# A change to a kernel

A Trainium2 kernel in raw Bass. Each change is traced through the code before it is run; then its result is given, and at the end why.

## The inputs

The reference program's inputs, by name, type and shape:

~~~text
x: float32 [64, 64, 256]
ctx_1024: float32 [64, 256, 256]
L0_xattn_ln_gamma: float32 [256]
L0_xattn_ln_beta: float32 [256]
L0_xattn_w_q: float32 [256, 1024]
L0_xattn_w_kv: float32 [256, 2048]
L0_xattn_w_out: float32 [1024, 256]
L0_xattn_b_out: float32 [256]
L0_xattn_gate: float32 [1]
L0_attn_w_qkv: float32 [256, 768]
L0_attn_w_out: float32 [256, 256]
L0_attn_b_out: float32 [256]
L0_attn_void_q: float32 [1, 16, 1, 16]
L0_attn_void_k: float32 [1, 16, 1, 16]
L0_attn_void_v: float32 [1, 16, 1, 16]
L0_attn_attention_trace: float32 [16, 1, 1]
L0_attn_temperature_factor: float32 [16, 1, 1]
L0_ffn_controller: float32 [256, 16, 4]
L0_ffn_f1: float32 [256, 16, 4, 64]
L0_ffn_f2: float32 [16, 4, 64, 256]
L0_ffn_bias: float32 [16, 4, 64]
L1_xattn_wq: float32 [256, 256]
L1_xattn_wk: float32 [256, 256]
L1_xattn_wv: float32 [256, 256]
L1_xattn_wo: float32 [256, 256]
L1_xattn_rel_bias: float32 [32, 16]
L1_attn_W_Iq: float32 [256, 128]
L1_attn_W_Ik: float32 [256, 128]
L1_attn_W_Iw: float32 [256, 4]
L1_attn_gate_bias: float32 [4]
L1_attn_head_bias: float32 [16]
L1_attn_W_q: float32 [256, 256]
L1_attn_W_k: float32 [256, 256]
L1_attn_W_v: float32 [256, 256]
L1_attn_W_gv: float32 [256, 256]
L1_attn_W_go: float32 [256, 256]
L1_attn_W_o: float32 [256, 256]
L1_attn_variance_ema: float32 []
L1_ffn_CB: float32 [256, 256]
L1_ffn_SCB: float32 [256]
L1_ffn_bias: float32 [256]
~~~

## The kernel

This version passes the check below. Parts that the changes do not touch are left out, as marked.

~~~python
import numpy as np
from contextlib import ExitStack
import concourse.bass as bass
from concourse import mybir
from concourse.alu_op_type import AluOpType as ALU
F32 = mybir.dt.float32
ACT = mybir.ActivationFunctionType
AX = mybir.AxisListType.X
P = 128
D = 256
DH = D // P
SQ = 64
SK = 256
BPR = P // SQ
KT = SK // P
CT = BPR * KT
H = 16
# ... lines 18 to 20 left out
HD = D // H
HS = 32
J = P // HS
T = H // J
EPS = 1e-5
IH = 4
SINK = 4
K_BASE, K_MIN = 128, 32
DROPS = SQ - K_MIN
BUCKETS, MAX_DISTANCE = 32, 128
# ... lines 31 to 39 stand in the diff
EP = EX // 2
F = 64
GR = P // NE
CR = 8
# ... lines 44 to 47 left out
    def __init__(self, sem, per, head, early=0):
        self.sem, self.per, self.head, self.early = sem, per, head, early
    def at(self, r, k):
        return r * self.per + (k + self.head + self.early)
def bc(ap, axis, n):
    v = ap.unsqueeze(axis)
    return v.to_broadcast([*v.shape[:axis], n, *v.shape[axis + 1:]])
def perceiver_kernel(nc, x, ctx, L0x, L0a, ffn, L1x, L1a, L1f, consts, out):
    B = x.shape[0]
    ROUNDS = B // BPR
# ... lines 58 to 64 left out
    with stack:
        def sb(name, shape, where=stack):
            return where.enter_context(nc.sbuf_tensor(name, [P, *shape], F32))
        def sem(name):
            return stack.enter_context(nc.semaphore(name))
# ... lines 70 to 75 left out
        pe_event, dve_event, act_event, pool_event = map(event_of, ("pe", "dve", "act", "pool"))
        dma_event = event_of("dma", 16)
        banks = stack.enter_context(nc.psum_tensor("banks", [P, 8, 512], F32))
# ... lines 79 to 91 left out
        wv3 = sb("wv3", [DH, D])
        wgv3 = sb("wgv3", [DH, D])
        wgo3 = sb("wgo3", [DH, D])
        wo3 = sb("wo3", [DH, D])
        gate_bias = sb("gate_bias", [IH])
        head_gate = sb("head_gate", [J, T])
        avg_inv = sb("avg_inv", [1])
        rope_cos = sb("rope_cos", [HD // 2])
# ... lines 100 to 105 stand in the diff
        A = lambda name, shape: sb(name, shape, a_mem)
        wq0 = A("wq0", [DH, INNER])
        wkv0 = A("wkv0", [DH, 2 * INNER])
# ... lines 109 to 165 left out
        C = lambda name, shape: sb(name, shape, c_mem)
# ... lines 167 to 176 left out
        cxnT = C("cxnT", [DH, P])
# ... lines 178 to 197 left out
        x3 = C("x3", [D])
        index_qk = C("index_qk", [2, P])
        rope = C("rope", [4, 2 * H, HD // 2])
# ... lines 201 to 221 stand in the diff
        o3 = C("o3", [D])
        o3n = C("o3n", [D])
        o3T = C("o3T", [DH, P])
# ... lines 225 to 235 left out
        c_setup = sem("c_setup")
# ... lines 237 to 250 left out
        head_right_moved = dve_event(sem("head_right_moved"), 2)
# ... lines 252 to 275 left out
        dev_ready = dve_event(sem("dev_ready"), 1)
        dev_squared = act_event(sem("dev_squared"), 1)
        qk_pad_ready = dve_event(sem("qk_pad_ready"), 1)
# ... lines 279 to 293 stand in the diff
        proj2_ps = banks[:, 4, D:2 * D]
        tail_bank = banks[:, 5, :]
        rel_ps = banks[0:H, 5, 0:SPAN]
        b_mem = ExitStack()
        stack.enter_context(b_mem)
        Bm = lambda name, shape: sb(name, shape, b_mem)
# ... lines 300 to 411 left out
        left, right = banks[:, 6, :], banks[:, 7, :]
# ... lines 413 to 433 left out
        def _(sp):
            for event in events["dma"]:
                sp.sem_inc(event.sem, event.head)
            def load(dst, src, event=consts_loaded, **how):
                sp.dma_start(dst, src, **how).then_inc(event, 16)
# ... lines 439 to 495 left out
            for dst, src in ((wv2, L1x["wv"]), (wo2, L1x["wo"]), (w_iw, L1a["W_Iw"]), (wv3, L1a["W_v"]), (wgv3, L1a["W_gv"]),
                             (wgo3, L1a["W_go"]), (wo3, L1a["W_o"])):
                load_c(dst[:, :, :], halves(src))
            for n, (wi, w) in enumerate(((L1a["W_Iq"], L1a["W_q"]), (L1a["W_Ik"], L1a["W_k"]))):
                load_c(w_index[:, :, n, :], halves(wi))
# ... lines 501 to 507 stand in the diff
            sp.wait_ge(rel_stored, 16)
            for q in range(SQ):
                for b in range(BPR):
# ... lines 511 to 528 left out
            sp.wait_ge(a_x_stored.sem, a_x_stored.at(ROUNDS, 0))
# ... lines 530 to 550 left out
            def chunk_b(c, first, ahead):
# ... lines 552 to 562 left out
                for i in range(CR):
                    rows = bass.ds(c * (CR * P) + i * P, P)
# ... lines 565 to 568 left out
                    sp.dma_start(xb_res[:, i % 2, :], x_after_a[rows, :]).then_inc(xb_again[i % 2].sem, 16)
# ... lines 570 to 574 left out
                sp.dma_start(x_after_b[rows, :], xb_out[:, (CR - 1) % 2, :]).then_inc(xb_stored[(CR - 1) % 2].sem, 16)
# ... lines 576 to 599 left out
            load_tokens_c(0)
            load(cb[:, :, :], halves(L1f["CB"]), cb_loaded)
            load(cb_scale[:, :], L1f["SCB"].partition_broadcast(P), cb_loaded)
# ... lines 603 to 612 stand in the diff
        @block.gpsimd
        def _(pool):
            for event in events["pool"]:
# ... lines 616 to 662 left out
        def _(pe):
# ... lines 664 to 667 left out
            def round_a(r, attend, ahead, context_ahead):
                filled = [0 if attend and ahead else -2]
                def fill(bank, make, back):
                    pe.wait_ge(fill_moved.sem, fill_moved.at(r + 1, filled[0] - back))
                    filled[0] += 1
                    make(bank).then_inc(fill_made.sem, 1)
                def transposes(src, n, base=0):
                    def make(bank):
                        for t in range(n):
                            last = pe.transpose(bank[:, t * P:(t + 1) * P], src[:, (base + t) * P:(base + t + 1) * P], ident[:, :])
                        return last
                    return make
                def products(parts):
                    def make(bank):
                        for cols, lhs, rhs in parts:
                            for h in range(DH):
                                last = pe.matmul(bank[:, cols], lhs(h), rhs(h), start=h == 0, stop=h == DH - 1)
                        return last
                    return make
                tile = lambda i: slice(i * P, (i + 1) * P)
                def context(n):
                    pe.wait_ge(a_ctx_loaded.sem, a_ctx_loaded.at(n, 16))
                    for h, bank in enumerate((left, right)):
                        def make(bank):
                            for t in range(CT):
                                last = pe.transpose(bank[:, tile(t)], c_in[:, t, tile(h)], ident[:, :])
                            return last
# ... lines 695 to 697 left out
                def keys(i):
# ... lines 699 to 708 left out
                def scores(i):
# ... lines 710 to 714 left out
                    for b in range(BPR):
                        for hh in range(2):
                            rows = slice(hh * D0, (hh + 1) * D0)
# ... lines 718 to 731 left out
                def outputs(i):
# ... lines 733 to 735 left out
                    for hh in range(2):
                        cols = slice((2 * i + hh) * D0, (2 * i + hh + 1) * D0)
# ... lines 738 to 743 left out
                def rows(half):
# ... lines 745 to 781 left out
                def own_scores():
                    pe.wait_ge(q1_moved.sem, q1_moved.at(r, 1))
                    pe.wait_ge(k1_moved.sem, k1_moved.at(r, 1))
                    for t in range(T):
                        for j in range(J):
                            rows = slice(HS * j, HS * (j + 1))
# ... lines 788 to 798 left out
                def own_outputs():
# ... lines 800 to 803 left out
                    for j in range(J):
                        for t in range(T):
                            rows = slice((t % 2) * SQ, (t % 2 + 1) * SQ)
# ... lines 807 to 940 left out
            def round_c(r, cross, own, ahead):
# ... lines 942 to 953 left out
                def fill(side, make, by="act"):
                    moved(side)
                    movers[side] = by
                    counts[side, by] += 1
                    make(sides[side][0]).then_inc(sides[side][1].sem, 1)
                def transposes(src, n, base=0):
                    def make(bank):
                        for t in range(n):
                            last = pe.transpose(bank[:, t * P:(t + 1) * P], src[:, (base + t) * P:(base + t + 1) * P], ident[:, :])
                        return last
                    return make
                def product(lhs, rhs, cols):
                    def make(bank):
                        for h in range(DH):
                            last = pe.matmul(bank[:, cols], lhs(h), rhs(h), start=h == 0, stop=h == DH - 1)
                        return last
                    return make
                def products(parts):
                    def make(bank):
                        for part in parts:
                            last = product(*part)(bank)
                        return last
                    return make
                def context(n):
                    pe.wait_ge(c_ctx_loaded.sem, c_ctx_loaded.at(n, 16))
                    for h, side in enumerate(("left", "right")):
                        def make(bank):
                            for t in range(CT):
                                last = pe.transpose(bank[:, t * P:(t + 1) * P], cc_in[:, t, h * P:(h + 1) * P], ident[:, :])
                            return last
# ... lines 984 to 987 left out
                def keys(t):
# ... lines 989 to 1005 left out
                def scores(t):
# ... lines 1007 to 1012 left out
                    for b in range(BPR):
                        for j in range(J):
                            rows = slice(HS * j, HS * (j + 1))
# ... lines 1016 to 1024 left out
                def outputs(t):
# ... lines 1026 to 1029 left out
                    for j in range(J):
                        cols = slice((J * t + j) * HD, (J * t + j + 1) * HD)
# ... lines 1032 to 1036 left out
                def rows():
# ... lines 1038 to 1055 left out
                def head_match():
# ... lines 1057 to 1059 left out
                    for b in range(BPR):
                        for j in range(J):
                            rows = slice(HS * j, HS * (j + 1))
                            toks = slice(b * SQ, (b + 1) * SQ)
                            last = pe.matmul(match_ps[toks, j, :], index_qk[rows, 0, toks], index_qk[rows, 1, toks],
                                             start=True, stop=True)
                    last.then_inc(match_made.sem, 1)
# ... lines 1067 to 1081 stand in the diff
                        fill("head_left", transposes(qk_pad[:, n].rearrange("p t j c -> p (t j c)"), T))
                    moved("head_left")
                    pe.wait_ge(match_read.sem, match_read.at(r + 1, 1))
                    for t in range(T):
                        for b in range(BPR):
                            for j in range(J):
                                rows = slice(HS * j, HS * (j + 1))
# ... lines 1089 to 1092 left out
                def own_probs():
                    pe.wait_ge(e3_ready.sem, e3_ready.at(r, 1))
                    for n in range(2):
                        fill("tail", transposes(e3[:, :, :, :].rearrange("p j t k -> p (j t k)"), 4, 4 * n))
                def own_outputs():
# ... lines 1098 to 1103 stand in the diff
                            for t in range(T):
                                rows = slice((t % 2) * SQ, (t % 2 + 1) * SQ)
# ... lines 1106 to 1112 stand in the diff
                    fill("tail", transposes(o3n, DH))
                def own_projection():
                    moved("tail")
                    fill("tail", product(lambda h: o3T[:, h, :], lambda h: wo3[:, h, :], slice(0, D)), "dve")
# ... lines 1117 to 1154 left out
                if cross:
                    head_match()
                if own:
# ... lines 1158 to 1168 stand in the diff
                    head_scores()
                for side, (_, _, movers_of, _) in sides.items():
                    for by, event in movers_of.items():
                        expected = event.per if (own if side == "tail" else cross) else 0
                        if side in ("left", "right") and cross and not ahead:
# ... lines 1174 to 1183 left out
        def _(act):
            for event in events["act"]:
                act.sem_inc(event.sem, event.head)
            def round_a(r, attend, ahead, context_ahead):
                filled = [0 if attend and ahead else -2]
                def move(bank, dst, cols=slice(0, 512), parts=None, **how):
                    filled[0] += 1
                    act.wait_ge(fill_made.sem, fill_made.at(r + 1, filled[0]))
                    src = bank[:, cols]
                    if parts:
                        src = src.rearrange("p (h n) -> p h n", h=parts)
                    act.activation(dst, src, ACT.Copy, **how).then_inc(fill_moved.sem, 1)
# ... lines 1196 to 1199 left out
                def keys(i):
# ... lines 1201 to 1216 left out
                def rows(half):
                    act.wait_ge(rows_made.sem, rows_made.at(r, half + 1))
# ... lines 1219 to 1275 left out
            act.activation(head_gate[:, :, :], head_gate[:, :, :], ACT.Exp, scale=-1.0).then_inc(c_head_exp, 1)
            act.activation(tanh_gate0[:, :], gate0[:, :], ACT.Tanh).then_inc(a_setup, 1)
# ... lines 1278 to 1283 left out
            act.wait_ge(fill_moved.sem, fill_moved.at(ROUNDS, -1))
            act.wait_ge(o1T_moved.sem, o1T_moved.at(ROUNDS, 0))
            act.nop().then_inc(phase_a_done, 1)
            act.wait_ge(phase_a_done, 4)
            def chunk_b(c):
# ... lines 1289 to 1302 left out
                for n in range(DH * 4):
                    h, q = n // 4, n % 4
                    act.wait_ge(interT_made.sem, interT_made.at(c, 2 * n + 1))
                    eight = slice(16 * q + 0, 16 * q + 8)
# ... lines 1307 to 1317 left out
            def round_c(r, cross, own, ahead):
# ... lines 1319 to 1329 left out
                def move(side, dst, cols=slice(0, 512), parts=None, func=ACT.Copy, skip=0, **how):
                    made(side, skip)
                    src = sides[side][0][:, cols]
                    if parts:
                        src = src.rearrange("p (h n) -> p h n", h=parts)
                    act.activation(dst, src, func, **how).then_inc(sides[side][2].sem, 1)
# ... lines 1336 to 1338 left out
                def keys(t):
# ... lines 1340 to 1357 left out
                def head_gates():
                    made("head_left")
                    act.wait_ge(o3_ready.sem, o3_ready.at(r + 1, 0))
                    act.activation(out_gate[:, D:], left[:, D:D + IH], ACT.Copy)
                    act.activation(out_gate[:, 0:D], left[:, 0:D], ACT.Tanh, scale=0.5).then_inc(head_left_moved.sem, 1)
                def head_match():
# ... lines 1364 to 1370 stand in the diff
                    act.wait_ge(s3_made.sem, s3_made.at(r + 1, 1))
                    act.wait_ge(o3_read.sem, o3_read.at(r + 1, 0))
                    for n in range(2):
                        last = act.activation(e3[:, 2 * n:2 * n + 2], s1_ps[:, 2 * n:2 * n + 2], ACT.Copy)
# ... lines 1375 to 1379 left out
                def own_exp():
                    act.wait_ge(e3_scaled.sem, e3_scaled.at(r, 1))
                    act.activation(e3[:, :, :, :], e3[:, :, :, :], ACT.Exp).then_inc(e3_ready.sem, 1)
# ... lines 1383 to 1407 left out
                if cross:
                    move("head_left", cxnT[:, :, :], two, DH)
                if own:
                    move("tail", o3T[:, :, :], two, DH)
                if cross:
# ... lines 1413 to 1419 stand in the diff
                if cross:
                    head_match()
# ... lines 1422 to 1434 left out
        def _(dve):
# ... lines 1436 to 1438 left out
            dve.tensor_scalar(head_gate[:, :, :], head_gate[:, :, :], LEAST, None, ALU.max).then_inc(c_head_clamped, 1)
            dve.wait_ge(a_weights_loaded, n_a_weights[0])
            setup = sem("a_dve_setup")
            dve.tensor_scalar(qscale[:, :], trace[:, :], -1.0, None, ALU.mult).then_inc(setup, 1)
# ... lines 1443 to 1445 left out
            dve.tensor_tensor(tfac[:, :], trace[:, :], tfac[:, :], ALU.mult).then_inc(setup, 1)
            dve.wait_ge(setup, 3)
            dve.tensor_scalar(tfac[:, :], tfac[:, :], 1.0, 1.0, ALU.add, ALU.max).then_inc(setup, 1)
            dve.wait_ge(setup, 4)
            dve.reciprocal(tfac[:, :], tfac[:, :]).then_inc(setup, 1)
            dve.wait_ge(setup, 5)
            dve.tensor_scalar(qscale[:, :], tfac[:, :], D ** -0.5, None, ALU.mult).then_inc(a_setup, 2)
            dve.wait_ge(a_setup, 3)
            def round_a(r, attend, ahead, context_ahead):
                steps, norms = {"cross": 0, "own": 0}, [0]
                def then(ins, who="cross"):
                    event, n = (dve_step, r + 1) if who == "cross" else (dve1_step, r)
                    steps[who] += 1
                    ins.then_inc(event.sem, 1)
                    dve.wait_ge(event.sem, event.at(n, steps[who]))
                quarters = lambda bank: bank.rearrange("p (h n) -> p h n", h=4)
                def variance(src):
# ... lines 1463 to 1465 left out
                    dve.tensor_scalar(var_eps[:, :], mean_var[:, 1:2], EPS, None, ALU.add).then_inc(var_ready.sem, 1)
# ... lines 1467 to 1470 left out
                def normal_x(part):
# ... lines 1472 to 1477 left out
                    elif part == 2:
                        normalized(yn[:, :])
                        then(dve.tensor_tensor(yn[:, :], yn[:, :], g0[:, :], ALU.mult))
                        dve.tensor_tensor(xn[:, :], yn[:, :], b0[:, :], ALU.add).then_inc(xn_ready.sem, 1)
# ... lines 1482 to 1493 left out
                def normal_rows(half):
                    eight = slice(8 * half, 8 * half + 8)
                    dve.wait_ge(probs_ready.sem, probs_ready.at(r, 4 * half + 4))
                    then(dve.reciprocal(row_inv[:, eight], row_sum[:, eight]), "own")
                    dve.wait_ge(o_made.sem, o_made.at(r, 4 * half + 4))
                    dve.tensor_tensor(o[:, 512 * half:512 * half + 512].rearrange("p (h c) -> p h c", c=D0),
                                      o_ps[:, 512 * half:512 * half + 512].rearrange("p (h c) -> p h c", c=D0),
                                      bc(row_inv[:, eight], 2, D0), ALU.mult).then_inc(o_ready.sem, 1)
# ... lines 1502 to 1513 left out
                def cross_result():
                    dve.wait_ge(proj_made.sem, proj_made.at(r, 1))
                    dve.tensor_tensor(y[:, :], proj_ps, bo0[:, :], ALU.add).then_inc(proj_read.sem, 1)
# ... lines 1517 to 1526 left out
                def own_norm():
# ... lines 1528 to 1530 left out
                    dve.tensor_scalar(var_eps1[:, :], mean_var1[:, 1:2], EPS, None, ALU.add).then_inc(var1_ready.sem, 1)
# ... lines 1532 to 1539 left out
                    then(dve.tensor_reduce(m1[:, :].rearrange("p (j t) -> p j t", j=J), s1_ps, AX, ALU.max), "own")
                    then(dve.tensor_tensor(m1[:, :], m1[:, :], void_ps, ALU.max), "own")
# ... lines 1542 to 1549 left out
                    then(dve.tensor_reduce(m1[:, :], e1_keys, AX, ALU.add), "own")
                    then(dve.tensor_tensor(m1[:, :], m1[:, :], e1_void, ALU.add), "own")
                    then(dve.reciprocal(m1[:, :], m1[:, :]), "own")
                    then(dve.tensor_tensor(per_head(o1[:, :]), per_head(void_v[:, :]), by_jt(e1_void), ALU.mult), "own")
# ... lines 1554 to 1588 left out
            dve.wait_ge(x_out_ready.sem, x_out_ready.at(ROUNDS, 0))
# ... lines 1590 to 1594 left out
            def chunk_b(c):
                steps = [0]
                def then(ins):
                    steps[0] += 1
                    ins.then_inc(b_step.sem, 1)
                    dve.wait_ge(b_step.sem, b_step.at(c, steps[0]))
                def norm(i):
# ... lines 1602 to 1606 left out
                    dve.tensor_scalar(b_var_eps[:, :], b_mean_var[:, 1:2], EPS, None, ALU.add).then_inc(b_var_ready.sem, 1)
                    dve.wait_ge(b_rstd_ready.sem, b_rstd_ready.at(c, i + 1))
                    dve.tensor_scalar(xnb[:, i, :], xb_in[:, i % 2, :], b_mean_var[:, 0:1], b_rstd[:, :],
                                      ALU.subtract, ALU.mult).then_inc(xnb_ready.sem, 1)
                    dve.wait_ge(xnb_ready.sem, xnb_ready.at(c, i + 1))
                def choose(i):
# ... lines 1613 to 1619 left out
                    dve.tensor_tensor(permT[0:EX, i % 2, :].rearrange("p (g t) -> p g t", t=NE), lg,
                                      bc(top[0:EX, :], 2, NE), ALU.is_equal).then_inc(permT_ready.sem, 1)
# ... lines 1622 to 1646 left out
                for q in range(4):
                    tile = innerT[:, 8 * q:8 * q + 8, :]
                    dve.wait_ge(inner_made.sem, inner_made.at(c, q + 1))
                    dve.tensor_tensor(tile, banks[:, q % 2, :].rearrange("p (n g) -> p n g", g=G),
                                      bc(expert_bias[:, 8 * q:8 * q + 8], 2, G), ALU.add).then_inc(inner_read.sem, 1)
                    dve.wait_ge(inner_read.sem, inner_read.at(c, q + 1))
                    for e in range(2):
                        half = slice(e * F, (e + 1) * F)
                        last = dve.tensor_scalar(diagonal[half, 8 * q:8 * q + 8, e, :], tile[half], 0.0, None, ALU.max)
                    last.then_inc(inner_ready.sem, 1)
                for n in range(DH * 4):
                    h, q = n // 4, n % 4
                    dve.wait_ge(interT_made.sem, interT_made.at(c, 2 * n + 2))
                    eight = slice(16 * q + 8, 16 * q + 16)
# ... lines 1661 to 1679 left out
            dve.wait_ge(c_head_exp, 1)
            dve.wait_ge(cb_loaded, 48)
            dve.wait_ge(c_weights_loaded, n_c_weights[0])
# ... lines 1683 to 1692 stand in the diff
                def then(ins, who="own"):
                    event, n = (c2_step, r + 1) if who == "cross" else (c_step, r)
                    steps[who] += 1
                    ins.then_inc(event.sem, 1)
                    dve.wait_ge(event.sem, event.at(n, steps[who]))
                def carry():
                    dve.tensor_copy(carrier[:, :], ident[:, 0:1])
                def normal_x(n):
# ... lines 1701 to 1708 left out
                    dve.tensor_scalar(var_eps2[:, :], mean_var2[:, 1:2], EPS, None, ALU.add).then_inc(var2_ready.sem, 1)
# ... lines 1710 to 1712 left out
                def biased(t):
                    dve.wait_ge(s2_made.sem, s2_made.at(r + 1, t + 1))
                    if t >= 2:
                        before = 5 if ahead else 3
                        dve.wait_ge(c_right_made.sem, c_right_made.at(r + 1, before + t - 2))
                    dve.tensor_copy(carrier2[:, t:t + 1], ident[:, 0:1])
                    for j in range(J):
                        last = dve.tensor_tensor_reduce(probs2[:, t % 2, j, :], s2_ps[:, j, :], rel[:, J * t + j, :], -1.0, FAR,
                                                        ALU.add, ALU.min, neg_max2[:, t, j:j + 1])
                    last.then_inc(s2_read.sem, 1)
                def cross_result():
# ... lines 1724 to 1726 left out
                    dve.tensor_tensor(o2[:, :].rearrange("p (h c) -> p h c", h=H), o2_ps.rearrange("p (h c) -> p h c", h=H),
                                      bc(row_sum2[:, :, :].rearrange("p t j -> p (t j)"), 2, HD), ALU.mult).then_inc(o2_ready.sem, 1)
                def cross_x3():
                    dve.wait_ge(proj2_made.sem, proj2_made.at(r + 1, 1))
                    dve.wait_ge(x3_copied.sem, x3_copied.at(r + 1, 0))
                    dve.tensor_tensor(x3[:, :], proj2_ps, cx_res[:, :], ALU.add).then_inc(x3_ready.sem, 1)
                    dve.wait_ge(x3_ready.sem, x3_ready.at(r + 1, 1))
                flat = lambda a: a[:, :, :, :].rearrange("p j t s -> p (j t) s")
                flat2 = lambda a: a[:, :, :].rearrange("p j t -> p (j t)")
                def norm(dst, src, var, rstd, ready, n, who):
# ... lines 1737 to 1739 left out
                    dve.tensor_scalar(c_var_eps[:, :], c_mean_var[:, 1:2], EPS, None, ALU.add).then_inc(var.sem, 1)
                    dve.wait_ge(rstd.sem, rstd.at(n, 1))
                    dve.tensor_scalar(dst, src, c_mean_var[:, 0:1], c_rstd[:, :], ALU.subtract, ALU.mult).then_inc(ready.sem, 1)
                def head_rope():
# ... lines 1744 to 1749 left out
                    dve.tensor_tensor(rope[:, 3], pairs[:, 1], table(rope_cos), ALU.mult).then_inc(head_right_moved.sem, 1)
                    dve.wait_ge(head_right_moved.sem, head_right_moved.at(r + 1, 1))
                    padded = qk_pad[:, :, :, :, :].rearrange("p n t j c -> p (n t j) c")
                    dve.tensor_tensor(padded[:, :, 0:HD // 2], rope[:, 0], rope[:, 1], ALU.subtract)
                    dve.tensor_tensor(padded[:, :, HD // 2:HD], rope[:, 2], rope[:, 3], ALU.add).then_inc(qk_pad_ready.sem, 1)
                def head_index():
                    dve.wait_ge(match_made.sem, match_made.at(r + 1, 1))
                    dve.tensor_tensor(match, match_ps, bc(gate_bias[:, :], 2, SQ), ALU.add).then_inc(match_read.sem, 1)
                    dve.wait_ge(match_read.sem, match_read.at(r + 1, 1))
                    dve.wait_ge(head_left_moved.sem, head_left_moved.at(r + 1, 3))
                    dve.tensor_scalar(match, match, LEAST, None, ALU.max)
                    dve.tensor_scalar(weight, out_gate[:, D:], LEAST, None, ALU.max).then_inc(weight_ready.sem, 1)
                    dve.tensor_scalar(out_gate[:, 0:D], out_gate[:, 0:D], 0.5, 0.5, ALU.mult, ALU.add)
                    dve.wait_ge(match_exp.sem, match_exp.at(r + 1, 1))
                    then(dve.tensor_scalar(match_w[:, :], match_w[:, :], 1.0, None, ALU.add), "cross")
# ... lines 1765 to 1803 stand in the diff
                def own_sums():
                    dve.wait_ge(e3_ready.sem, e3_ready.at(r, 1))
                    then(dve.tensor_reduce(m3[:, :], flat(e3), AX, ALU.add))
                    then(dve.reciprocal(m3[:, :], m3[:, :]))
                def own_outputs():
# ... lines 1809 to 1815 left out
                    dve.tensor_tensor(o3n[:, :], o3[:, :], out_gate[:, 0:D], ALU.mult).then_inc(o3_ready.sem, 1)
                def own_x4():
                    dve.wait_ge(tail_made.sem, tail_made.at(r, 4))
                    dve.wait_ge(x3_copied.sem, x3_copied.at(r, 1))
                    dve.tensor_tensor(x4[:, :], tail_bank[:, 0:D], x3_own[:, :], ALU.add).then_inc(tail_dve_moved.sem, 1)
# ... lines 1821 to 1823 left out
                def own_result():
                    dve.wait_ge(tail_made.sem, tail_made.at(r, 6))
                    dve.tensor_tensor(y4[:, :], tail_bank[:, 0:D], cb_scale[:, :], ALU.mult).then_inc(tail_dve_moved.sem, 1)
                    dve.wait_ge(tail_dve_moved.sem, tail_dve_moved.at(r, 2))
                    dve.wait_ge(c_x_stored.sem, c_x_stored.at(r, 0))
# ... lines 1829 to 1845 stand in the diff
                    own_sums()
                if cross:
                    cross_x3()
# ... lines 1849 to 1857 left out
                if cross:
                    head_index()
                    head_values()
# ... lines 1861 to 1867 stand in the diff
            round_c(ROUNDS - 2, True, True, False)
            round_c(ROUNDS - 1, False, True, False)
# ... lines 1870 to 1878 left out
def buckets():
    distance = np.arange(SPAN) - (SQ - 1)
    half = BUCKETS // 2
# ... lines 1882 to 1886 left out
def angles():
# ... lines 1888 to 1892 left out
    scale = np.float32(1.0) + np.float32(31.0) * ramp
    token = (np.arange(P) % SQ).astype(np.float32)
    freqs = token[:, None] / scale[None] * inv_freq[None]
    return np.concatenate([freqs, freqs], axis=-1)[:, ::2].astype(np.float32)
# ... lines 1897 to 1899 left out
def shape_constants():
    rows = np.arange(P)
    query, keys = (rows % SQ)[:, None], np.arange(SQ)[None]
    return {
        "ident": np.eye(P, dtype=np.float32),
        "tie": np.linspace(0.0, 1e-6, NE, dtype=np.float32),
        "bucket_of_distance": (np.arange(BUCKETS)[:, None] == buckets()[None]).astype(np.float32),
# ... lines 1907 to 1914 stand in the diff
    import concourse.bacc as bacc
    from concourse.bass_utils import run_bass_kernel_spmd
# ... lines 1917 to 1929 left out
~~~

## The check

Each version is built for the chip and then run in the instruction-level simulator with its race detector on. The run must end, and the outputs must be finite and agree with the reference within bounds. A version can fail by a data race, a semaphore race, a deadlock, NaN or inf, wrong values, a read of memory that it has not written, or a refusal by the build. The simulator fills memory that was never written with NaN and refuses most reads of bytes that still belong to an earlier tile.

## Change 1, to the kernel above

~~~diff
--- before.py
+++ after.py
@@ -31,9 +31,11 @@
 SPAN = SQ + SK
 LEAST = -88.0
 FAR = 3.0e38
-TINY = float(np.finfo(np.float32).tiny)
-DROPPED = -4.0
-BARRED_BELOW = -3.5
+RAISE = 2.0 ** 64
+LEAST_IMP = 2.0 ** -62
+NOT_ZERO = 2.0 ** -90
+DROPPED = -(2.0 ** 70)
+STEEP = 2.0 ** 100
 NE = 16
 ES = 4
 EX = NE * ES
@@ -100,6 +102,10 @@
         rope_sin = sb("rope_sin", [HD // 2])
         causal = sb("causal", [SQ])
         excluded = sb("excluded", [SQ])
+        barred = sb("barred", [SQ])
+        n_barred = sb("n_barred", [1])
+        var_gate = sb("var_gate", [J, T])
+        neg_floor = sb("neg_floor", [J, T])
         drop_below = sb("drop_below", [DROPS])
         a_mem = ExitStack()
         stack.enter_context(a_mem)
@@ -201,21 +207,32 @@
         qk_pad = C("qk_pad", [2, T, J, HS])
         qk3T = C("qk3T", [2, T, P])
         out_gate = C("out_gate", [D + IH])
-        v_gate = C("v_gate", [BPR, D])
-        v3 = C("v3", [BPR, D])
+        v_gate = C("v_gate", [D])
+        v3 = C("v3", [D])
+        v3_across = C("v3_across", [D])
         match_w = C("match_w", [IH * SQ + IH])
         match = match_w[:, 0:IH * SQ].rearrange("p (h s) -> p h s", h=IH)
         weight = match_w[:, IH * SQ:]
         carrier = C("carrier", [1])
         carrier2 = C("carrier2", [T])
-        imp = C("imp", [J, T, SQ])
-        dev = C("dev", [J, T, SQ])
-        mean3 = C("mean3", [J, T])
+        restart = C("restart", [H, SQ])
+        mean3 = C("mean3", [IH])
+        dev = C("dev", [IH, SQ])
+        var3 = C("var3", [IH])
         keep_n = C("keep_n", [J, T])
-        no_drop = C("no_drop", [H, DROPS])
-        z = C("z", [H, SQ])
-        low8 = C("low8", [H, 8])
-        barred = C("barred", [J, T, SQ])
+        live = C("live", [J, T, DROPS])
+        z = C("z", [IH, SQ])
+        z_barred = C("z_barred", [IH, SQ])
+        low = C("low", [IH, DROPS])
+        low_live = C("low_live", [J, T, DROPS])
+        last_low = C("last_low", [J, T])
+        ties = C("ties", [J, T, DROPS])
+        n_ties = C("n_ties", [J, T])
+        room = C("room", [J, T])
+        floored = C("floored", [J, T])
+        above = C("above", [J, T, SQ])
+        tied = C("tied", [H, SQ])
+        order = C("order", [H, SQ])
         m3 = C("m3", [H])
         e3 = C("e3", [J, T, SQ])
         p3T = C("p3T", [H // 2, P])
@@ -279,15 +296,17 @@
         s3_made = pe_event(sem("s3_made"), 1)
         s3_moved = act_event(sem("s3_moved"), 1)
         barred_added = dve_event(sem("barred_added"), 1)
+        restart_set = sem("restart_set")
+        v3_crossed = dma_event(sem("v3_crossed"), 32)
         e3_scaled = dve_event(sem("e3_scaled"), 1)
         e3_ready = act_event(sem("e3_ready"), 1)
         o3_made = pe_event(sem("o3_made"), 1)
         o3_read = dve_event(sem("o3_read"), 2)
         o3_ready = dve_event(sem("o3_ready"), 1)
         c_out_ready = dve_event(sem("c_out_ready"), 1)
-        c_step = dve_event(sem("c_step"), 25)
+        c_step = dve_event(sem("c_step"), 30)
         x2_step = dve_event(sem("x2_step"), 2)
-        c2_step = dve_event(sem("c2_step"), 11)
+        c2_step = dve_event(sem("c2_step"), 12)
         s2_ps = banks[:, 0:J, 0:SK]
         match_ps = banks[:, 0:J, SK:SK + SQ]
         o2_ps = banks[:, 4, 0:D]
@@ -501,7 +520,7 @@
                 load_c(w_qk3[:, :, n, :], halves(w))
             load_c(gate_bias[:, :], L1a["gate_bias"].partition_broadcast(P))
             for dst, name in ((rope_cos, "rope_cos"), (rope_sin, "rope_sin"), (causal, "causal"), (excluded, "excluded"),
-                              (drop_below, "drop_below")):
+                              (barred, "barred"), (n_barred, "n_barred"), (drop_below, "drop_below")):
                 load_c(dst[:, :], consts[name])
             sp.wait_ge(rel_moved, 1)
             sp.dma_start(rel_dram, rel_row_sb).then_inc(rel_stored, 16)
@@ -603,10 +622,17 @@
             load(cb_bias[:, :], L1f["bias"].partition_broadcast(P), cb_loaded)
             load_c_context(1)
             load_c_x(1)
+            def cross_values_c(r):
+                sp.wait_ge(head_right_moved.sem, head_right_moved.at(r, 2))
+                for b in range(BPR):
+                    sp.dma_start(v3_across[(1 - b) * SQ:(2 - b) * SQ, :], v3[b * SQ:(b + 1) * SQ, :]).then_inc(v3_crossed.sem, 16)
+            cross_values_c(0)
             with sp.Fori(0, ROUNDS - 2) as r:
                 load_c_context(r + 2)
                 load_c_x(r + 2)
+                cross_values_c(r + 1)
                 store_c(r)
+            cross_values_c(ROUNDS - 1)
             store_c(ROUNDS - 2)
             store_c(ROUNDS - 1)
             sp.wait_ge(c_x_stored.sem, c_x_stored.at(ROUNDS, 0))
@@ -1067,15 +1093,8 @@
                 def head_gates():
                     fill("head_left", products([(lambda h: cxnT[:, h, :], lambda h: wgo3[:, h, :], slice(0, D)),
                                                 (lambda h: cxnT[:, h, :], lambda h: w_iw[:, h, :], slice(D, D + IH))]))
-                def twice(w):
-                    def make(bank):
-                        for half in range(2):
-                            for b in range(BPR):
-                                for h in range(DH):
-                                    last = pe.matmul(bank[half * SQ:(half + 1) * SQ, b * D:(b + 1) * D],
-                                                     cxnT[:, h, b * SQ:(b + 1) * SQ], w[:, h, :], start=h == 0, stop=h == DH - 1)
-                        return last
-                    return make
+                def head_values(w):
+                    return product(lambda h: cxnT[:, h, :], lambda h: w[:, h, :], slice(0, D))
                 def head_scores():
                     pe.wait_ge(qk_pad_ready.sem, qk_pad_ready.at(r + 1, 1))
                     for n in range(2):
@@ -1098,6 +1117,7 @@
                     moved("tail")
                     if cross:
                         pe.wait_ge(s2_read.sem, s2_read.at(r + 1, T))
+                    pe.wait_ge(v3_crossed.sem, v3_crossed.at(r, 32))
                     pe.nop().then_inc(quads_opened, 1)
                     for j in range(J):
                         for b in range(BPR):
@@ -1106,7 +1126,7 @@
                                 cols = slice((J * t + j) * HD, (J * t + j + 1) * HD)
                                 toks = own_rows_of(b)
                                 last = pe.matmul(o1_ps[toks, t % 2, cols], p3T[rows, 2 * j + t // 2, toks],
-                                                 v3[rows, b, cols], start=True, stop=True)
+                                                 (v3 if t % 2 == b else v3_across)[rows, cols], start=True, stop=True)
                     last.then_inc(o3_made.sem, 1)
                 def own_rows():
                     pe.wait_ge(o3_ready.sem, o3_ready.at(r, 1))
@@ -1158,11 +1178,11 @@
                     own_projection()
                 if cross:
                     head_gates()
-                    fill("head_left", twice(wgv3))
+                    fill("head_left", head_values(wgv3))
                 if own:
                     own_x4()
                 if cross:
-                    fill("head_right", twice(wv3), "dve")
+                    fill("head_right", head_values(wv3), "dve")
                 if own:
                     own_linear()
                 if cross:
@@ -1364,7 +1384,7 @@
                     act.wait_ge(weight_ready.sem, weight_ready.at(r + 1, 1))
                     act.activation(match_w[:, :], match_w[:, :], ACT.Exp, scale=-1.0).then_inc(match_exp.sem, 1)
                     act.wait_ge(dev_ready.sem, dev_ready.at(r + 1, 1))
-                    act.activation(dev[:, :, :, :], dev[:, :, :, :], ACT.Square).then_inc(dev_squared.sem, 1)
+                    act.activation(dev[:, :, :], dev[:, :, :], ACT.Square).then_inc(dev_squared.sem, 1)
                 def head_scores():
                     move("head_left", qk3T[:, 0], parts=T, scale=HD ** -0.5)
                     move("head_left", qk3T[:, 1], parts=T)
@@ -1413,7 +1433,7 @@
                     move("head_left", index_qk[:, :, :], slice(0, 2 * P), 2)
                 if cross:
                     head_gates()
-                    move("head_left", v_gate[:, :, :], parts=BPR, func=ACT.Tanh, scale=0.5)
+                    move("head_left", v_gate[:, :], slice(0, D), func=ACT.Tanh, scale=0.5)
                 if own:
                     move("tail", xn4T[:, :, :], two, DH, skip=1)
                     counts["tail"] += 1
@@ -1683,10 +1703,20 @@
             dve.tensor_scalar(head_gate[:, :, :], head_gate[:, :, :], 1.0, None, ALU.add).then_inc(c_setup, 1)
             dve.tensor_scalar(avg_inv[:, :], avg_inv[:, :], 1e-6, None, ALU.max).then_inc(c_setup, 1)
             dve.tensor_scalar(cb_scale[:, :], cb_scale[:, :], 1.0 / 127.0, None, ALU.mult).then_inc(c_setup, 1)
+            dve.memset(restart[:, :, :], 1.0).then_inc(restart_set, 1)
+            dve.wait_ge(restart_set, 1)
+            dve.memset(restart[:, :, 0:1], 0.0).then_inc(restart_set, 1)
             dve.wait_ge(c_setup, 3)
-            dve.reciprocal(head_gate[:, :, :], head_gate[:, :, :]).then_inc(c_setup, 1)
+            dve.tensor_scalar(neg_floor[:, :, :], head_gate[:, :, :], -LEAST_IMP, None, ALU.mult).then_inc(c_setup, 1)
             dve.reciprocal(avg_inv[:, :], avg_inv[:, :]).then_inc(c_setup, 1)
             dve.wait_ge(c_setup, 5)
+            dve.reciprocal(head_gate[:, :, :], head_gate[:, :, :]).then_inc(c_setup, 1)
+            dve.wait_ge(c_setup, 6)
+            dve.tensor_tensor(var_gate[:, :, :], head_gate[:, :, :], head_gate[:, :, :], ALU.mult).then_inc(c_setup, 1)
+            dve.wait_ge(c_setup, 7)
+            dve.tensor_scalar(var_gate[:, :, :], var_gate[:, :, :], K_BASE / SQ, avg_inv[:, :], ALU.mult, ALU.mult).then_inc(c_setup, 1)
+            dve.wait_ge(c_setup, 8)
+            dve.wait_ge(restart_set, 2)
             dve.wait_ge(c_pads_zeroed, 1)
             def round_c(r, cross, own, ahead):
                 steps, own_norms = {"cross": 0, "own": 0}, [0]
@@ -1765,39 +1795,56 @@
                     then(dve.reciprocal(match_w[:, :], match_w[:, :]), "cross")
                     then(dve.tensor_tensor(match, match, bc(weight, 2, SQ), ALU.mult), "cross")
                     then(dve.tensor_tensor(match, match, bc(causal[:, :], 1, IH), ALU.mult), "cross")
-                    then(dve.tensor_tensor(imp[:, :, :, :], bc(match, 1, J), bc(head_gate[:, :, :], 3, SQ), ALU.mult), "cross")
-                    then(dve.tensor_reduce(flat2(mean3), flat(imp), AX, ALU.add), "cross")
-                    then(dve.tensor_scalar(mean3[:, :, :], mean3[:, :, :], 1.0 / SQ, None, ALU.mult), "cross")
-                    dve.tensor_tensor(flat(dev), flat(imp), bc(flat2(mean3), 2, SQ), ALU.subtract).then_inc(dev_ready.sem, 1)
+                    then(dve.tensor_reduce(mean3[:, :], match, AX, ALU.add), "cross")
+                    then(dve.tensor_scalar(mean3[:, :], mean3[:, :], 1.0 / SQ, None, ALU.mult), "cross")
+                    dve.tensor_tensor(dev[:, :, :], match, bc(mean3[:, :], 2, SQ), ALU.subtract).then_inc(dev_ready.sem, 1)
+                    for dst, start in ((z, excluded), (z_barred, barred)):
+                        then(dve.scalar_tensor_tensor(dst[:, :, :], match[:, :, ::-1], RAISE, bc(start[:, :], 1, IH), ALU.mult,
+                                                      ALU.subtract, reverse1=True), "cross")
                 def head_values():
                     dve.wait_ge(head_left_moved.sem, head_left_moved.at(r + 1, 4))
-                    then(dve.tensor_scalar(v_gate[:, :, :], v_gate[:, :, :], 0.5, 0.5, ALU.mult, ALU.add), "cross")
+                    then(dve.tensor_scalar(v_gate[:, :], v_gate[:, :], 0.5, 0.5, ALU.mult, ALU.add), "cross")
                     dve.wait_ge(head_right_made.sem, head_right_made.at(r + 1, 2))
-                    dve.tensor_tensor(v3[:, :, :], right.rearrange("p (b n) -> p b n", b=BPR), v_gate[:, :, :], ALU.mult)\
-                       .then_inc(head_right_moved.sem, 1)
+                    dve.tensor_tensor(v3[:, :], right[:, 0:D], v_gate[:, :], ALU.mult).then_inc(head_right_moved.sem, 1)
                 def own_keep():
                     dve.wait_ge(dev_squared.sem, dev_squared.at(r, 1))
-                    then(dve.tensor_reduce(flat2(keep_n), flat(dev), AX, ALU.add))
-                    then(dve.tensor_scalar(keep_n[:, :, :], keep_n[:, :, :], K_BASE / SQ, avg_inv[:, :], ALU.mult, ALU.mult))
-                    then(dve.tensor_scalar(keep_n[:, :, :], keep_n[:, :, :], float(K_MIN), None, ALU.max))
-                    then(dve.tensor_tensor(no_drop[:, :, :], bc(flat2(keep_n), 2, DROPS), bc(drop_below[:, :], 1, H), ALU.is_ge))
-                    then(dve.tensor_scalar(no_drop[:, :, :], no_drop[:, :, :], -100.0, None, ALU.mult))
-                    then(dve.scalar_tensor_tensor(z[:, :, :], flat(imp)[:, :, ::-1], TINY, bc(excluded[:, :], 1, H), ALU.max,
-                                                  ALU.subtract, reverse1=True))
-                def own_drop(n):
+                    then(dve.tensor_reduce(var3[:, :], dev[:, :, :], AX, ALU.add))
+                    then(dve.tensor_tensor(keep_n[:, :, :], bc(var3[:, :], 1, J), var_gate[:, :, :], ALU.mult))
+                    then(dve.tensor_tensor(flat(live), bc(drop_below[:, :], 1, H), bc(flat2(keep_n), 2, DROPS), ALU.is_gt))
+                def own_lowest(n):
+                    eight = slice(8 * n, 8 * n + 8)
                     carry()
-                    for h in range(H):
-                        last = dve.max(low8[:, h, :], z[:, h, :])
+                    for t in range(IH):
+                        last = dve.max(low[:, t, eight], z[:, t, :])
                     then(last)
-                    then(dve.tensor_tensor(low8[:, :, :], low8[:, :, :], no_drop[:, :, 8 * n:8 * n + 8], ALU.add))
-                    carry()
-                    for h in range(H):
-                        last = dve.match_replace(z[:, h, :], low8[:, h, :], z[:, h, :], DROPPED)
-                    then(last)
+                    if n < DROPS // 8 - 1:
+                        carry()
+                        for t in range(IH):
+                            last = dve.match_replace(z[:, t, :], low[:, t, eight], z[:, t, :], DROPPED)
+                        then(last)
+                def own_last_low():
+                    then(dve.tensor_tensor(low_live[:, :, :, :], bc(low[:, :, :], 1, J), bc(neg_floor[:, :, :], 3, DROPS), ALU.min))
+                    then(dve.tensor_tensor(flat(low_live), flat(low_live), flat(live), ALU.mult))
+                    then(dve.tensor_reduce(flat2(last_low), flat(low_live), AX, ALU.min))
+                    then(dve.tensor_tensor(flat(ties), flat(low_live), bc(flat2(last_low), 2, DROPS), ALU.is_equal))
+                    dve.tensor_reduce(flat2(n_ties), flat(ties), AX, ALU.add)
+                    then(dve.tensor_tensor(room[:, :, :], neg_floor[:, :, :], last_low[:, :, :], ALU.subtract))
+                    then(dve.scalar_tensor_tensor(room[:, :, :], room[:, :, :], -1.0, room[:, :, :], ALU.mult, ALU.max))
+                    then(dve.tensor_scalar(floored[:, :, :], room[:, :, :], 0.0, n_barred[:, :], ALU.is_equal, ALU.mult))
+                    then(dve.scalar_tensor_tensor(n_ties[:, :, :], floored[:, :, :], 0.5, n_ties[:, :, :], ALU.add, ALU.add))
+                def own_above():
+                    then(dve.tensor_tensor(above[:, :, :, :], bc(z_barred[:, :, :], 1, J), bc(last_low[:, :, :], 3, SQ), ALU.subtract))
+                    then(dve.tensor_tensor(flat(above), flat(above), bc(flat2(room), 2, SQ), ALU.min))
+                    then(dve.tensor_scalar(tied[:, :, :], flat(above), 0.0, None, ALU.is_equal))
+                    then(dve.tensor_tensor(tied[:, :, 0], tied[:, :, 0], flat2(n_ties), ALU.subtract))
+                def own_order():
+                    line = lambda a: a[:, :, :].rearrange("p h s -> p (h s)")
+                    then(dve.tensor_tensor_scan(line(order), line(restart), line(tied), 0.0, ALU.mult, ALU.add))
+                    then(dve.scalar_tensor_tensor(flat(above), flat(above), STEEP, order[:, :, :], ALU.mult, ALU.subtract))
                 def own_barred():
-                    then(dve.tensor_scalar(flat(barred), z[:, :, ::-1], BARRED_BELOW, -1e30, ALU.is_le, ALU.mult))
                     dve.wait_ge(s3_moved.sem, s3_moved.at(r, 1))
-                    dve.tensor_tensor(e3[:, :, :, :], e3[:, :, :, :], barred[:, :, :, :], ALU.add).then_inc(barred_added.sem, 1)
+                    dve.scalar_tensor_tensor(flat(e3), flat(above)[:, :, ::-1], -1e30, flat(e3), ALU.mult, ALU.min)\
+                       .then_inc(barred_added.sem, 1)
                     dve.wait_ge(barred_added.sem, barred_added.at(r, 1))
                     then(dve.tensor_reduce(m3[:, :], flat(e3), AX, ALU.max))
                     dve.tensor_tensor(flat(e3), flat(e3), bc(m3[:, :], 2, SQ), ALU.subtract).then_inc(e3_scaled.sem, 1)
@@ -1829,17 +1876,28 @@
                     dve.tensor_tensor(cx_out[:, :], y4[:, :], x4[:, :], ALU.add).then_inc(c_out_ready.sem, 1)
                 if cross and not own:
                     normal_x(0)
+                topk = (own_keep, lambda: own_lowest(0), lambda: own_lowest(1), lambda: own_lowest(2), lambda: own_lowest(3),
+                        own_last_low, own_above, own_order, own_barred)
                 if own:
-                    own_keep()
-                for t in range(T):
-                    if own and t < T - 1:
-                        own_drop(t)
-                    if cross:
-                        biased(t)
+                    for step in topk[:3]:
+                        step()
+                if cross:
+                    biased(0)
                 if own:
-                    own_drop(T - 1)
+                    for step in topk[3:5]:
+                        step()
+                if cross:
+                    biased(1)
                 if own:
-                    own_barred()
+                    for step in topk[5:7]:
+                        step()
+                if cross:
+                    biased(2)
+                if own:
+                    for step in topk[7:]:
+                        step()
+                if cross:
+                    biased(3)
                 if cross:
                     cross_result()
                 if own:
@@ -1861,7 +1919,6 @@
                 if own:
                     own_result()
                 assert steps == {"cross": c2_step.per * cross, "own": c_step.per * own}, steps
-            assert DROPS // 8 == T
             round_c(-1, True, False, True)
             with nc.Fori(0, ROUNDS - 2, engines=(mybir.EngineType.DVE,), head_slot={mybir.EngineType.DVE: 0}) as r:
                 round_c(r, True, True, True)
@@ -1907,8 +1964,10 @@
         "rope_cos": np.cos(angles()).astype(np.float32),
         "rope_sin": np.sin(angles()).astype(np.float32),
         "causal": (keys <= query).astype(np.float32),
-        "excluded": np.where(keys > query, -6.0, np.where(keys < SINK, -2.0, 0.0))[:, ::-1].astype(np.float32),
-        "drop_below": (query + 1 - np.arange(DROPS)[None]).astype(np.float32),
+        "excluded": np.where(keys > query, -6 * RAISE, np.where(keys < SINK, -2 * RAISE, -NOT_ZERO))[:, ::-1].astype(np.float32),
+        "barred": np.where(keys > query, 2.0 ** 80, np.where(keys < SINK, -2 * RAISE, -NOT_ZERO))[:, ::-1].astype(np.float32),
+        "n_barred": (SQ - 1 - query).astype(np.float32),
+        "drop_below": np.where(query + 1 - np.arange(DROPS)[None] > K_MIN, query + 1 - np.arange(DROPS)[None], -1).astype(np.float32),
         "own_group": (rows[:, None] // NE == np.arange(GR)[None]).astype(np.float32),
     }
 def kernel(**inputs):
~~~

### Trace

1. Hunks in order.
 - Constants: RAISE 2^64, LEAST_IMP 2^-62, NOT_ZERO 2^-90, DROPPED -2^70, STEEP 2^100.
 - Persistent tiles `barred`, `n_barred`, `var_gate`, `neg_floor`.
 - C tiles: `v_gate` and `v3` halved, `v3_across` added; `imp`, `no_drop`, `low8` and the C tile `barred` removed; `restart`, `low`, `low_live`, `ties`, `above`, `tied`, `order` and others added.
 - Semaphores `restart_set` and `v3_crossed`; `c_step` 25 to 30, `c2_step` 11 to 12.
 - SP: two constant loads, and `cross_values_c`.
 - PE: `twice` becomes `head_values`; a wait and an rhs choice in `own_outputs`.
 - ACT: shapes of `dev` and `v_gate`.
 - DVE: setup, `head_index`, `head_values`, the drop logic, the place of `biased(t)`.
 - Host constants.

2. Space. The C tiles change by about +6.4 KB per partition and the persistent ones by 388 bytes. The other tiles are left out, so no total can be formed. The semaphore total cannot be formed either.

3. Values layout. `product` puts all 128 tokens in rows and D columns in the bank. ACT reads `slice(0, D)`; DVE reads `right[:, 0:D]`. Both match. Batch b lies at partitions 64b to 64b+63 of `v3`. The DMA for b=0 fills `v3_across[64:128]` from `v3[0:64]`, and b=1 fills `v3_across[0:64]`, so every byte is written. In `own_outputs`, rows begin at 64(t%2). With t%2 == b, `v3[rows]` is batch b. With t=1, b=0, `v3_across[64:128]` holds batch 0. All four cases are right.

4. Is `v3_across` ordered against PE? `cross_values_c(0)` waits for `head_right_moved.at(0, 2)`, raised by DVE in round_c(-1). In trip r, `cross_values_c(r + 1)` waits for the increment made in round_c(r). That DVE write waits for `head_right_made.at(r + 1, 2)`, and PE makes that fill after `own_outputs` of round r. The Trainium skill's TensorE page says matmuls start and complete in program order, so the old `v3` and `v3_across` have been read. The other way, PE waits `v3_crossed.at(r, 32)`, both DMAs at 16 each, before reading.

5. Can DVE overwrite `v3` under the DMA? The next write needs a later PE fill, and PE passed `v3_crossed.at(r, 32)` before making it. This closes. The same wait precedes the issue of the next pair of DMAs, so increments of two rounds never mix in one wait. The last pair, `cross_values_c(ROUNDS - 1)`, serves the final round and follows round_c(ROUNDS - 2).

6. Can SP hang? In trip r the new wait follows both loads for r+2 and precedes `store_c(r)`. DVE reaches `head_values` before `own_result`, so the new wait is met sooner than the output that the store needs. The store of r-1 was issued a trip earlier. No cycle appears.

7. Setup counts. `c_setup` goes to 3; `neg_floor` and the `avg_inv` reciprocal make 5; the gate reciprocal 6; the two `var_gate` steps 7 and 8. Each in-place change follows a wait, and `neg_floor` reads `head_gate` before its reciprocal. `restart` is set to 1, waited for, then column 0 is cleared; `restart_set` 2 is awaited. The memset follows `cb_loaded` 48, whose DMAs follow the phase C token load on SP; the waits before that load are left out.

8. Step totals. Cross: `head_index` had six `then` and one in `head_values`; now eight and one. It replaces `imp` by `z` and `z_barred`, net +1, so 12. Own: formerly 6 + 12 + 2 + 2 = 22 of 25, leaving 3. Now keep 3, lowest 4 + 3, last_low 8, above 4, order 2, barred 1, sums 2: 27, plus 3 gives 30. The assert holds.

9. `n_ties` is reduced with no increment. Is its later read ordered? Three `then` waits on later DVE instructions stand before the `n_ties` update. The Trainium skill describes the VectorE queue as strict FIFO, so these waits on later DVE instructions cover the earlier reduce, and this closes. `z`, `z_barred` and `dev` for r+1 are written in `head_index`, after `own_above` and `own_keep` of r on the same queue with waits between.

10. Reordered `biased(t)`. `own_barred` now stands before `biased(3)` and waits for `s3_moved.at(r, 1)`, which ACT raises in round r-1. No step moved ahead waits on this round's cross work, so `biased(t)` cannot be locked out.

11. Drop logic. `z` is `start - match * 2^64`, reversed. `low` holds the 32 largest of z. `neg_floor` is -2^-62 / gate, which is TINY rescaled. `live` compares against -1 where the old K_MIN clamp forbade a drop; `keep_n` is not negative, so this agrees. `last_low` is the last dropped value. q=20: nothing is live, `last_low` is 0, `room` = |neg_floor|; visible keys have above ≤ -2^-90, times 2^100 gives at most -1024, and order is -32.5, so they stay negative and are kept. Future keys are positive and barred. q=63: up to 32 are live; strictly lower keys are positive, and ties are taken in reversed order while the count is at most `n_ties`, because of the 0.5.

12. Floored case: room 0 turns future keys and floored ones into ties; `n_barred` = 63-q adds the future keys, which come first in reversed order. The count is right. The scan restarts at each 64, since restart is 0 there, after `tied[:, :, 0]` has had `n_ties` taken off.

13. Overflow? `above` near 2^58 times 2^100 passes 2^128, so ±inf lands in `above`. Is NaN made? `order` is finite, so inf - order stays inf. Then inf * -1e30 and `ALU.min` with e3 give e3 for kept keys and -inf for barred ones. At least one key is kept per row, so m3 is finite, -inf - m3 is -inf, and Exp gives 0 (the Trainium skill's ScalarE page gives −Inf→0). No inf-inf or 0*inf is formed. The outputs stay finite; a check on intermediates would object, but the stated requirement names the outputs.

14. Operands. `low_live`, `above` and `keep_n` use the broadcast shapes that `imp` used. `n_barred` is a [P,1] scalar beside an immediate, as `avg_inv` was. `barred` and `n_barred` are loaded through `load_c`, and DVE waits on `c_weights_loaded`.

15. Weighing. No ordering fault, count error or wrong selection was found. The riskiest new access is the DMA-filled `v3_across`, closed by `pe.wait_ge(v3_crossed.sem, v3_crossed.at(r, 32))` and the in-order PE fill behind `head_right_moved`. The remaining doubts are infinities in `above` and the unseen space. The forecast is a pass.

Verdict before the run: it passes the check (chance of passing: 66 in 100).

### Result

The version produced NaN or inf.

~~~text
NonfiniteError: above has 51836 nonfinite elements, 39.5477294921875%
~~~

## Trying a fix

Step 13 found this overflow: `above` times `STEEP` leaves fp32 range, and the message counts 51836 such elements of `above`. The check also covers intermediates. A symmetric cap of 2^-80 before `STEEP` keeps signs and zeros, and keeps `own_barred` from storing -inf in `e3`.

~~~diff
--- before.py
+++ after.py
@@ -37,4 +37,5 @@
 DROPPED = -(2.0 ** 70)
 STEEP = 2.0 ** 100
+CAP = 2.0 ** -80
 NE = 16
 ES = 4
@@ -305,5 +306,5 @@
         o3_ready = dve_event(sem("o3_ready"), 1)
         c_out_ready = dve_event(sem("c_out_ready"), 1)
-        c_step = dve_event(sem("c_step"), 30)
+        c_step = dve_event(sem("c_step"), 31)
         x2_step = dve_event(sem("x2_step"), 2)
         c2_step = dve_event(sem("c2_step"), 12)
@@ -1836,4 +1837,5 @@
                     then(dve.tensor_tensor(above[:, :, :, :], bc(z_barred[:, :, :], 1, J), bc(last_low[:, :, :], 3, SQ), ALU.subtract))
                     then(dve.tensor_tensor(flat(above), flat(above), bc(flat2(room), 2, SQ), ALU.min))
+                    then(dve.tensor_scalar(flat(above), flat(above), CAP, -CAP, ALU.min, ALU.max))
                     then(dve.tensor_scalar(tied[:, :, :], flat(above), 0.0, None, ALU.is_equal))
                     then(dve.tensor_tensor(tied[:, :, 0], tied[:, :, 0], flat2(n_ties), ALU.subtract))
~~~

After the cap, the product with `STEEP` is at most 2^20 and the later product with -1e30 about 1e36, both finite. Nonzero differences of at least 2^-90 still give 1024, above any value of `order`. One `then` more makes `c_step` 31, and no tile is added. What remains is a second fault in code that the stopped run had not reached, such as the masking or the values exchange. Chance of passing: 82 in 100.

The patched version passed the check.

The run confirms that no tested value is non-finite now and that the longer count of `c_step` holds; the patched version was not run on a chip. It does not show that both sides of the cap are needed, nor that 2^-80 is the only bound that would do. The overflow is gone from the intermediate tiles. By the arithmetic of step 13 the outputs are the same with and without the cap, so the patch quiets the check and mends no wrong output. Given up are magnitudes above 2^-80, which later lines do not use, and one more counted DVE step per own round.

## Why change 1 failed

The deciding rule is the check's text, "NaN or inf", applied here to an intermediate tile. Before the change, the mask was a comparison result times -1e30, finite with no steep factor.

A chip would probably not be harmed: with inf, or with saturation, `ALU.min` still keeps `e3` or bars the key, and Exp gives 0 at −Inf, as step 13 says. This was not run on a chip.

The trace in hindsight. Step 13 reached the exact instruction and the inf, then dismissed it: "a check on intermediates would object, but the stated requirement names the outputs". The check also says that a version fails by "NaN or inf", without that limit. Reading that beside the overflow already found would have given the failure. Step 15 repeated the error by listing the infinities as a mere doubt.

Step 13's reasoning about the final values still stands as arithmetic: no NaN follows, since a kept key that overflows gives +inf into `ALU.min`, and a barred key that overflows gives -inf.

Step 8 miscounted one base: `head_index` formerly had seven `then` calls, not six, and now has eight. Its net of +1 and the total of 12 are right. The own count of 27 plus 3 recounts correctly, and the patched version raises it to 31. The space growth of 6368 bytes for the C tiles agrees with step 2.

To carry over. When a change multiplies scaled values by a large power of two to make a steep mask, bound the exponent of the operand first; under this checker an inf in an intermediate tile fails even if a later min removes it.
